# A change to a kernel

A Trainium2 kernel in raw Bass. Each change is traced through the code before it is run; then its result is given, and at the end why.

## The inputs

From the reference program:

~~~python
kernel_name = 'mk_sandwich_d1_jaxref_r4_ac2704'
_drawn_inputs = setup_inputs
def setup_inputs(seed: int=0):
    np.random.seed(seed)
    _w = jnp.asarray
    def _L0_attn_setup():
        import jax, jax.numpy as jnp
        import numpy as np
        DIM = 256
        HEADS = 16
        EPS = 1e-12
        key = jax.random.key(seed)
        ks = jax.random.split(key, 6)
        b, n, dim, h = (2, 512, DIM, HEADS)
        x = jax.random.normal(ks[0], (b, n, dim), dtype=jnp.float32)
        w_qkv = jax.random.normal(ks[1], (3 * dim, dim), dtype=jnp.float32) / np.sqrt(dim)
        w_out = jax.random.normal(ks[2], (dim, dim), dtype=jnp.float32) / np.sqrt(dim)
        b_out = jax.random.normal(ks[3], (dim,), dtype=jnp.float32) * 0.02
        norm_g = jnp.ones((1, h, 1, 1), dtype=jnp.float32)
        norm_b = jnp.zeros((1, h, 1, 1), dtype=jnp.float32)
        return {'x': x, 'w_qkv': w_qkv, 'w_out': w_out, 'b_out': b_out, 'norm_g': norm_g, 'norm_b': norm_b}
    _L0_attn_in = _L0_attn_setup()
    def _L0_ffn_setup():
        import jax, jax.numpy as jnp
        import numpy as np
        B, SEQ, DIM = (2, 1024, 256)
        E, S = (8, 128)
        HID = 4 * DIM
        SCALE = DIM ** 0.5
        def rmsnorm(x, gamma):
            n = jnp.linalg.norm(x, axis=-1, keepdims=True)
            return x / jnp.maximum(n, 1e-12) * SCALE * gamma
        key = jax.random.key(seed)
        ks = jax.random.split(key, 4)
        w_init = lambda k, shape: jax.random.normal(k, shape, dtype=jnp.float32) * 0.02
        return {'x': jax.random.normal(ks[0], (B, SEQ, DIM), dtype=jnp.float32), 'norm_gamma': jnp.ones((DIM,), jnp.float32), 'slot_norm_gamma': jnp.ones((DIM,), jnp.float32), 'slot_embeds': jax.random.normal(ks[1], (E, S, DIM), dtype=jnp.float32), 'w1': w_init(ks[2], (E, DIM, HID)), 'b1': jnp.zeros((E, HID), jnp.float32), 'w2': w_init(ks[3], (E, HID, DIM)), 'b2': jnp.zeros((E, DIM), jnp.float32)}
    _L0_ffn_in = _L0_ffn_setup()
    _d = {'L0_attn_x': _L0_attn_in['x'], 'L0_attn_w_qkv': _L0_attn_in['w_qkv'], 'L0_attn_w_out': _L0_attn_in['w_out'], 'L0_attn_b_out': _L0_attn_in['b_out'], 'L0_attn_norm_g': _L0_attn_in['norm_g'], 'L0_attn_norm_b': _L0_attn_in['norm_b'], 'L0_ffn_norm_gamma': _L0_ffn_in['norm_gamma'], 'L0_ffn_slot_norm_gamma': _L0_ffn_in['slot_norm_gamma'], 'L0_ffn_slot_embeds': _L0_ffn_in['slot_embeds'], 'L0_ffn_w1': _L0_ffn_in['w1'], 'L0_ffn_b1': _L0_ffn_in['b1'], 'L0_ffn_w2': _L0_ffn_in['w2'], 'L0_ffn_b2': _L0_ffn_in['b2']}
    _x0 = _d['L0_attn_x']
    _d['L0_attn_x'] = jax.random.normal(jax.random.fold_in(jax.random.key(seed), 1), (8, 512, 256), dtype=_x0.dtype)
    del _x0
    return _d
def setup_inputs(seed=0):
    import zlib
    import numpy as np
    out = dict(_drawn_inputs(seed))
    spreads = {'L0_attn_norm_g': (1.0, 0.2),
     'L0_attn_norm_b': (0.0, 0.1),
     'L0_ffn_norm_gamma': (1.0, 0.2),
     'L0_ffn_slot_norm_gamma': (1.0, 0.2),
     'L0_ffn_b1': (0.0, 0.1),
     'L0_ffn_b2': (0.0, 0.1)}
    factors = {'L0_attn_b_out': 4.533}
    for name, (base, spread) in spreads.items():
        noise = np.random.default_rng([zlib.crc32(name.encode()), seed]).standard_normal(out[name].shape)
        drawn = base * np.exp(spread * noise) if base else spread * noise
        out[name] = jnp.asarray(drawn.astype(out[name].dtype))
    for name, factor in factors.items():
        out[name] = (out[name] * factor).astype(out[name].dtype)
    return out
~~~

## The kernel

This version passes the check below. Parts that the changes do not touch are left out, as marked.

~~~python
from contextlib import ExitStack
import concourse.bass as bass
from concourse import mybir
from concourse.bass import ds
F32 = mybir.dt.float32
F32R = mybir.dt.float32r
ALU = mybir.AluOpType
ACT = mybir.ActivationFunctionType
AX = mybir.AxisListType
def attention_then_soft_moe(nc, x, wqkv_t, wout_t, bout, norm_g, norm_b, gamma, slot_gamma,
                            slots_in, w1, b1, w2, b2, identity, head_mask, head_pick, out):
    P = 128
    B, N, D = x.shape
    E, _, HID = w1.shape
    S = slots_in.shape[1]
    NT = N // P
    KD = D // P
    KH = HID // P
    HALVES = 2
    EH = E // HALVES
    BH = B // HALVES
    HALF = BH * S
    DZ = D + 2
    HPT = head_pick.shape[1]
    RING = 4
    XRING = 4
    LN_EPS = 1e-5
    NORM_EPS = 1e-12
    ROOT_D = float(D) ** 0.5
    PASSES = [(0, 0), (0, 1), (1, 0)]
    assert S == P and N == 512 and D == 256 and B == 8 and E == 8 and HALF == 512
    x2_dram = nc.dram_tensor("x2_scratch", [B, N, D], F32, kind="Internal").ap()
    comb_dram = nc.dram_tensor("combine_scratch", [B, E, P, N], F32, kind="Internal").ap()
    def token_tiles(ap):
        return ap.rearrange("b (t p) d -> p (b t) d", p=P)
# ... lines 36 to 39 left out
    with ExitStack() as ctx:
        def sem(name):
            return ctx.enter_context(nc.semaphore(name))
        def sb_in(scope):
            return lambda name, shape, dt=F32: scope.enter_context(nc.sbuf_tensor(name, shape, dt))
# ... lines 45 to 62 left out
        with ExitStack() as scope:
# ... lines 64 to 88 left out
            vb = sb("vb", [P, 2, KD])
            qT = sb("qT", [P, KD, N])
            qGq = sb("qGq", [P, KD, N])
            nrm = sb("nrm", [P, NT * KD * HPT])
# ... lines 93 to 137 left out
        bank = [ctx.enter_context(nc.psum_tensor(f"bank{i}", [P, 512], F32)) for i in range(8)]
# ... lines 139 to 172 left out
        gram_split = sem("gram_split")
        cw_in_psum = sem("cw_in_psum")
        cw_ready = sem("cw_ready")
        heads_in_psum = sem("heads_in_psum")
        sums_in_psum = sem("sums_in_psum")
        heads_ready = sem("heads_ready")
        qT_in_psum = sem("qT_in_psum")
        qT_ready = sem("qT_ready")
        gq_in_psum = sem("gq_in_psum")
        qGq_ready = sem("qGq_ready")
# ... lines 183 to 252 left out
        N_CONSTS = 9
        N_WEIGHTS = 2
        PAIRS = B // 2
        def attention_finished(eng):
            eng.wait_ge(x2_kept, B)
            eng.wait_ge(x2_stored, 16 * B)
            eng.wait_ge(snT_ready, KD * HALVES)
        def weights_finished(eng):
            eng.wait_ge(slots_ready, B * HALVES * KD)
            eng.wait_ge(comb_exp, B * E)
            for r in range(RING):
                eng.wait_ge(comb_stored[r], 16 * B * E // RING)
        def experts_finished(eng):
            eng.wait_ge(eo_steps, E * HALVES * KH)
            eng.wait_ge(eo_ready, E * HALVES)
        def alone(eng):
            eng.nop(nofuse=True)
        def x_rows(b, t, n):
            return xin[:, ds((b % XRING) * NT + t, n), :]
        def y_of(b):
            return y[:, ds(b % 2, 1)].rearrange("p a t d -> p (a t) d")
# ... lines 274 to 276 left out
            def load_x(b):
                sp.dma_start(xin[:, ds((b % XRING) * NT, NT), :], x_v[:, ds(b * NT, NT), :]).then_inc(x_loaded, 16)
# ... lines 279 to 290 left out
            sp.dma_start(sgam[:], slot_gamma).then_inc(consts_loaded, 16)
            sp.dma_start(se, slots_in.rearrange("e s d -> s e d")).then_inc(se_loaded, 16)
            sp.dma_start(b1_sb[:], b1).then_inc(consts_loaded, 16)
            sp.dma_start(b2_bc[:], b2.to_broadcast([P, E, D])).then_inc(consts_loaded, 16)
            def store_x2(b):
                sp.wait_ge(x2_ready, b + 1)
                sp.dma_start(x2_v[:, ds(b * NT, NT), :], proj[:]).then_inc(x2_stored, 16)
            for b in (2, 3):
                sp.wait_ge(x_loaded, 16 * b)
                load_x(b)
            with sp.Fori(4, B) as b:
                sp.wait_ge(x_loaded, 16 * b)
                alone(sp)
                store_x2(b - 4)
                load_x(b)
            with sp.Fori(B - 4, B) as b:
                store_x2(b)
            attention_finished(sp)
            def load_weights(e):
                sp.dma_start(w1_raw, w1_v[:, ds(e * KD, KD), :]).then_inc(w_loaded, 16)
                sp.dma_start(w2_raw, w2_v[:, ds(e * KH, KH), :]).then_inc(w_loaded, 16)
            def load_x2(b):
                sp.dma_start(x2[:], x2_v[:, ds(b * NT, NT), :]).then_inc(x2_loaded, 16)
            def store_combine(b, m):
                sp.wait_ge(comb_exp, b * E + m + 1)
                sp.dma_start(comb_v[:, ds(b * E + m, 1), :], comb[:, m % RING:m % RING + 1, :])\
                    .then_inc(comb_stored[m % RING], 16)
            load_x2(0)
            sp.wait_ge(y_ready, 1)
            load_x2(1)
            load_weights(0)
            with sp.Fori(1, B - 1) as b:
                sp.wait_ge(y_ready, b + 1)
                load_x2(b + 1)
                for m in range(E):
                    store_combine(b - 1, m)
            for b in (B - 2, B - 1):
                for m in range(E):
                    store_combine(b, m)
            weights_finished(sp)
            with sp.Fori(1, E) as e:
                sp.wait_ge(w_split, 2 * e)
                load_weights(e)
            sp.wait_ge(w_split, 2 * E)
            def load_combine(b, u):
                sp.dma_start(comb_in[u], comb_v[:, ds(b * E, E), :]).then_inc(comb_loaded[u], 16)
            def load_residual(b, u):
                sp.dma_start(x2_d[:, u], x2_v[:, ds(b * NT, NT), :]).then_inc(x2d_loaded[u], 16)
            def store_out(b, u):
                sp.wait_ge(out_ready, b + 1)
                sp.dma_start(out_v[:, ds(b * NT, NT), :], mix[:, u]).then_inc(out_stored[u], 16)
            load_combine(0, 0)
            experts_finished(sp)
            load_combine(1, 1)
            for u in range(2):
                load_residual(u, u)
            with sp.Fori(0, PAIRS - 1) as it:
                for u in range(2):
                    sp.wait_ge(comb_split, (2 * it + u + 1) * E)
                    load_combine(2 * it + u + 2, u)
                    store_out(2 * it + u, u)
                    load_residual(2 * it + u + 2, u)
            for u in range(2):
                store_out(B - 2 + u, u)
            for u in range(2):
                sp.wait_ge(out_stored[u], 16 * PAIRS)
            sp.wait_ge(x2_stored, 16 * B)
            for r in range(RING):
                sp.wait_ge(comb_stored[r], 16 * B * E // RING)
        @block.gpsimd
        def _(pool):
            def add_x(b):
                pool.wait_ge(p_normed, b + 1)
                alone(pool)
                nc.gpsimd.tensor_tensor(proj[:], proj[:], x_rows(b, 0, NT), ALU.add).then_inc(x2_ready, 1)
            with pool.Fori(0, B) as b:
                add_x(b)
            attention_finished(pool)
            def normalise_dispatch(b, m):
                pool.wait_ge(disp_inv, b * E + m + 1)
                alone(pool)
                nc.gpsimd.tensor_scalar(disp[:, m % RING, :], disp[:, m % RING, :], rz_disp[:, m:m + 1], 1.0,
                                        ALU.mult, ALU.mult).then_inc(disp_normed, 1)
            def rest_of_y(b, k):
                pool.wait_ge(y_hi, b * KD + k + 1)
                alone(pool)
                cols = slice(k * P, (k + 1) * P)
                nc.gpsimd.tensor_tensor(y_r[:, 1, :, cols], y_of(b)[:, :, cols], y_r[:, 0, :, cols].bitcast(F32),
                                        ALU.subtract).then_inc(y_split, 1)
            def weights_of(b):
                for m in range(E):
                    if m in (4, 6):
                        rest_of_y(b, m // 2 - 2)
                    normalise_dispatch(b, m)
            with pool.Fori(0, B) as b:
                weights_of(b)
        @block.tensor
        def _(pe):
            pe.wait_ge(ident_loaded, 16)
            def transpose_xn(b, first):
                pe.wait_ge(xn_ready, b + 1)
                if not first:
                    pe.wait_ge(cw_ready, b)
                for k in range(KD):
                    for t in range(NT):
                        last = pe.transpose(bank[k][:, t * P:(t + 1) * P], xn[:, t, k * P:(k + 1) * P], ident[:])
                    last.then_inc(xnT_in_psum, 1)
            def gram_of_x(b, first):
                pe.wait_ge(xn_split, b + 1)
                if not first:
                    pe.wait_ge(heads_ready, b)
                steps = [(t, i, j) for t in range(NT) for i, j in PASSES]
                for m in range(KD):
                    for n, (t, i, j) in enumerate(steps):
                        last = pe.matmul(bank[2][:, m * D:(m + 1) * D], xn_r[:, i, t, m * P:(m + 1) * P],
                                         xn_r[:, j, t, :], start=(n == 0), stop=(n == len(steps) - 1))
                last.then_inc(gram_in_psum, 1)
            def gram_times_kv(b):
                pe.wait_ge(gram_split, b + 1)
                pe.wait_ge(attn_w_split, 1)
                pe.wait_ge(qT_ready, b + 1)
                steps = [(k, i, j) for k in range(KD) for i, j in PASSES]
                for m in range(KD):
                    for n, (k, i, j) in enumerate(steps):
                        last = pe.matmul(bank[m][:, :], gram_r[:, i, k, m * P:(m + 1) * P],
                                         wqkv_r[:, j, k, D:3 * D], start=(n == 0), stop=(n == len(steps) - 1))
                last.then_inc(cw_in_psum, 1)
            def head_products(b):
                pe.wait_ge(cw_ready, b + 1)
                for h in range(KD):
                    for k in range(KD):
                        both = cw[:, k, :].rearrange("p (a c) -> p a c", a=2)[:, :, h * P:(h + 1) * P]
                        last = pe.matmul(bank[2][:, h * D:(h + 1) * D].rearrange("p (a c) -> p a c", a=2),
                                         wqkvT[:, k, D + h * P:D + (h + 1) * P], both,
                                         start=(k == 0), stop=(k == KD - 1))
                last.then_inc(heads_in_psum, 1)
                for h in range(KD):
                    for k in range(KD):
                        last = pe.matmul(bank[3][:, h:h + 1],
                                         wqkvT[:, k, 2 * D + h * P:2 * D + (h + 1) * P], xsum[:, k:k + 1],
                                         start=(k == 0), stop=(k == KD - 1))
                last.then_inc(sums_in_psum, 1)
            def queries(b):
                pe.wait_ge(xnT_split, b + 1)
                pe.wait_ge(attn_w_split, 1)
                steps = [(k, i, j) for k in range(KD) for i, j in PASSES]
                for h in range(KD):
                    for n, (k, i, j) in enumerate(steps):
                        last = pe.matmul(bank[h][:, :], wqkv_r[:, i, k, h * P:(h + 1) * P], xnT_r[:, j, k, :],
                                         start=(n == 0), stop=(n == len(steps) - 1))
                last.then_inc(qT_in_psum, 1)
            def gram_times_q(b, first):
                pe.wait_ge(heads_ready, b + 1)
                if first:
                    pe.wait_ge(snT_ready, KD * HALVES)
                else:
                    pe.wait_ge(oT_split, b)
                for h in range(KD):
                    last = pe.matmul(bank[4 + h][:, :], heads[:, h, 0, :], qT[:, h, :], start=True, stop=True)
                last.then_inc(gq_in_psum, 1)
            def outputs(b, first):
                if not first:
                    pe.wait_ge(proj_ready, b)
                for t in range(NT):
                    for h in range(KD):
                        at = (t % 2) * D + h * P
                        last = pe.matmul(bank[6 + t // 2][:, at:at + P], qT[:, h, t * P:(t + 1) * P],
                                         heads[:, h, 1, :], start=True, stop=True)
                last.then_inc(o_in_psum, 1)
            def norms(b):
                pe.wait_ge(qGq_ready, b + 1)
                for t in range(NT):
                    for h in range(KD):
                        at = (t * KD + h) * HPT
                        last = pe.matmul(bank[3][:, at:at + HPT], qGq[:, h, t * P:(t + 1) * P], head_sel[:],
                                         start=True, stop=True)
                last.then_inc(norm_in_psum, 1)
            def transpose_o(b):
                pe.wait_ge(o_scaled, b + 1)
                for h in range(KD):
                    for t in range(NT):
                        last = pe.transpose(bank[4 + h][:, t * P:(t + 1) * P], o_tok[:, t, h * P:(h + 1) * P], ident[:])
                    last.then_inc(oT_in_psum, 1)
            def projection(b):
                pe.wait_ge(oT_split, b + 1)
                steps = [(h, i, j) for h in range(KD) for i, j in PASSES]
                for t in range(NT):
                    for n, (h, i, j) in enumerate(steps):
                        last = pe.matmul(bank[6 + t // 2][:, (t % 2) * D:(t % 2 + 1) * D],
                                         oT_r[:, i, h, t * P:(t + 1) * P], wout_r[:, j, h, :],
                                         start=(n == 0), stop=(n == len(steps) - 1))
                last.then_inc(proj_in_psum, 1)
            def transpose_slots():
                for h in range(HALVES):
                    pe.wait_ge(se_normed, h + 1)
                    for k in range(KD):
                        for e in range(EH):
                            last = pe.transpose(bank[4 + 2 * h + k][:, e * S:(e + 1) * S],
                                                se[:, h * EH + e, k * P:(k + 1) * P], ident[:])
                        last.then_inc(seT_in_psum, 1)
            def attention(b, front=True, back=True, first_back=False):
                if front:
                    transpose_xn(b, not back)
                    gram_of_x(b, not back)
                if back:
                    gram_times_q(b - 1, first_back)
                    outputs(b - 1, first_back)
                    norms(b - 1)
                if front:
                    queries(b)
                if back:
                    transpose_o(b - 1)
                if front:
                    gram_times_kv(b)
                if back:
                    projection(b - 1)
                if front:
                    head_products(b)
            attention(0, back=False)
            transpose_slots()
            pe.wait_ge(consts_loaded, 16 * N_CONSTS)
            attention(1, first_back=True)
            with pe.Fori(2, B) as b:
                attention(b)
            attention(B, front=False)
            attention_finished(pe)
            def transpose_y(b, u, first=False):
                pe.wait_ge(y_ready, b + 1)
                for k in range(KD):
                    if not first and k == 0:
                        pe.wait_ge(tok_min_ready, b - 1)
                    if not first and k == 1:
                        pe.wait_ge(comb_shifted, (b - 1) * E)
                    for t in range(NT):
                        last = pe.transpose(bank[6 + k][:, t * P:(t + 1) * P], y[:, u, t, k * P:(k + 1) * P], ident[:])
                    last.then_inc(yT_in_psum, 1)
            def logits(b, m, first):
                if m >= 2 or not first:
                    pe.wait_ge(logits_kept, b * E + m - 1)
                steps = [(k, i, j) for k in range(KD) for i, j in PASSES]
                for n, (k, i, j) in enumerate(steps):
                    if m == 0 and (i, j) == PASSES[0]:
                        pe.wait_ge(yT_ready, b * KD + k + 1)
                    last = pe.matmul(bank[m % 2][:, :], snT[:, i, k, m * S:(m + 1) * S], yT_r[:, j, k, :],
                                     start=(n == 0), stop=(n == len(steps) - 1))
                last.then_inc(logits_in_psum, 1)
            def transpose_dispatch(b, m, first=False):
                pe.wait_ge(disp_normed, b * E + m + 1)
                if m >= 2 or not first:
                    pe.wait_ge(disp_split, b * E + m - 1)
                for t in range(NT):
                    last = pe.transpose(bank[2 + m % 2][:, t * S:(t + 1) * S], disp[:, m % RING, t * P:(t + 1) * P],
                                        ident[:])
                last.then_inc(dispT_in_psum, 1)
            fill_steps = [(t, i, j) for t in range(NT) for i, j in PASSES]
            def fill_slots(b, h, k, part, first=False):
                if part == 0:
                    pe.wait_ge(disp_split, b * E + (h + 1) * EH)
                    pe.wait_ge(y_split, b * KD + k + 1)
                    if h > 0 or not first:
                        pe.wait_ge(slots_ready, (b * HALVES + h - 1) * KD + k + 1)
                n_part = len(fill_steps) // 2
                for n in range(part * n_part, (part + 1) * n_part):
                    t, i, j = fill_steps[n]
                    last = pe.matmul(bank[4 + k][:, :], y_r[:, i, t, k * P:(k + 1) * P], disp_r[:, j, h, t, :],
                                     start=(n == 0), stop=(n == len(fill_steps) - 1))
                if part == 1:
                    last.then_inc(slots_in_psum, 1)
            def transpose_min(b, last=False):
                pe.wait_ge(run_min_step, (b + 1) * (E - 1))
                if not last:
                    pe.wait_ge(yT_ready, (b + 1) * KD + 1)
                for t in range(NT):
                    done = pe.transpose(bank[6][:, t * P:(t + 1) * P], run_min[:, t * P:(t + 1) * P], ident[:])
                done.then_inc(min_in_psum, 1)
            def spread_shift(b, last=False):
                pe.wait_ge(diag_ready, (b + 1) * NT)
                if last:
                    pe.wait_ge(comb_shifted, b * E)
                else:
                    pe.wait_ge(yT_ready, (b + 2) * KD)
                pe.matmul(bank[7][:, :], ones_r[:], diag[:].rearrange("p t n -> p (t n)"), start=True, stop=True)\
                    .then_inc(shift_in_psum, 1)
            def leftover(b, m, first=False, last=False):
                if m == 0:
                    transpose_min(b, last)
                if m < 2:
                    transpose_dispatch(b, E - 2 + m, first)
                if m < 6:
                    h, k = divmod(m // 2 + 1, KD)
                    fill_slots(b, h, k, m % 2, first)
                if m == 0:
                    spread_shift(b, last)
            def weights_of(b, u, first=False, second=False, last=False):
                for m in range(E):
                    if m == E - 1 and not last:
                        transpose_y(b + 1, 1 - u, first)
                    logits(b, m, first)
                    if m >= 2:
                        transpose_dispatch(b, m - 2, first)
                    if not first:
                        leftover(b - 1, m, second)
                    if m >= 6:
                        fill_slots(b, 0, 0, m - 6, first)
            transpose_y(0, 0, first=True)
            weights_of(0, 0, first=True)
            weights_of(1, 1, second=True)
            with pe.Fori(1, B // 2 - 1) as it:
                for u in range(2):
                    weights_of(2 * it + u, u)
            weights_of(B - 2, 0)
            weights_of(B - 1, 1, last=True)
            for m in range(6):
                leftover(B - 1, m, last=True)
            weights_finished(pe)
            def hidden(e, q, i, first):
                f, j = divmod(i, KH)
                if i == 0:
                    pe.wait_ge(w_split, 2 * (e + 1))
                if j == 0:
                    pe.wait_ge(sl_split, e * HALVES + f + 1)
                if i >= RING or not first:
                    pe.wait_ge(h_act, e * HALVES * KH + i - RING + 1)
                steps = [(k, a, c) for k in range(KD) for a, c in PASSES]
                for n, (k, a, c) in enumerate(steps):
                    last = pe.matmul(bank[i % RING][:, :], w1_r[:, q, a, k, j * P:(j + 1) * P], sl_r[:, f, c, k, :],
                                     start=(n == 0), stop=(n == len(steps) - 1))
                last.then_inc(h_in_psum, 1)
            def expert_out(e, q, i, first=False):
                f, j = divmod(i, KH)
                pe.wait_ge(h_split, e * HALVES * KH + i + 1)
                if j == 0 and not first:
                    pe.wait_ge(eo_ready, (e - 1) * HALVES + f + 1)
                for c in range(BH):
                    for n, (a, w) in enumerate(PASSES):
                        last = pe.matmul(bank[4 + 2 * f + c // 2][:, (c % 2) * D:(c % 2 + 1) * D],
                                         act_r[:, i % RING, a, c * S:(c + 1) * S], w2_r[:, q, w, j, :],
                                         start=(j == 0 and n == 0 and c % 2 == 0), stop=(j == KH - 1 and n == 2),
                                         skip_group_check=True)
                last.then_inc(eo_steps, 1)
            def expert(e, q, first=False):
                for i in range(HALVES * KH):
                    hidden(e, q, i, first)
                    if i >= 2:
                        expert_out(e, q, i - 2, first)
                    elif not first:
                        expert_out(e - 1, 1 - q, HALVES * KH - 2 + i)
            expert(0, 0, first=True)
            with pe.Fori(0, E // 2 - 1) as it:
                expert(2 * it + 1, 1)
                expert(2 * it + 2, 0)
            expert(E - 1, 1)
            for i in range(2):
                expert_out(E - 1, 1, HALVES * KH - 2 + i)
            experts_finished(pe)
            def combine(b, u):
                pe.wait_ge(eor_split, b + 1)
                if not (isinstance(b, int) and b < 2):
                    pe.wait_ge(mix_ready, b - 1)
                for m in range(E):
                    pe.wait_ge(comb_split, b * E + m + 1)
                    for t in range(NT):
                        for n, (i, j) in enumerate(PASSES):
                            last = pe.matmul(bank[4 * u + t][:, 0:DZ], comb_r[:, m % RING, i, t * P:(t + 1) * P],
                                             eo_r[:, u, j, m, :], start=(m == 0 and n == 0),
                                             stop=(m == E - 1 and n == 2))
                    last.then_inc(comb_used, 1)
            pe.wait_ge(eo_padded, 2)
            combine(0, 0)
            combine(1, 1)
            with pe.Fori(1, PAIRS) as it:
                for u in range(2):
                    combine(2 * it + u, u)
        @block.scalar
        def _(sc):
            act_fn = nc.scalar.activation
            def norm_slots():
                sc.wait_ge(se_loaded, 16)
                for e in range(E):
                    if e:
                        sc.wait_ge(se_squared, e)
                    act_fn(se_sq[:], se[:, e, :], ACT.Square, bias=zero_col[:], accum_out=se_sum[:, e:e + 1])\
                        .then_inc(se_squared, 1)
                sc.wait_ge(se_squared, E)
                act_fn(se_scale[:], se_sum[:], ACT.Sqrt, bias=zero_col[:]).then_inc(se_rooted, 1)
            def round_slots():
                sc.wait_ge(se_step, 3)
                for h in range(HALVES):
                    for k in range(KD):
                        sc.wait_ge(seT_in_psum, h * KD + k + 1)
                        act_fn(snT[:, 0, k, h * EH * S:(h + 1) * EH * S], bank[4 + 2 * h + k][:, :], ACT.Copy,
                               scale=both_gam[:, k:k + 1]).then_inc(snT_hi, 1)
            def root_x(b):
                sc.wait_ge(x_aggr, b + 1)
                act_fn(rstd[:], mv[:, :, 1], ACT.Sqrt, bias=eps_ln[:]).then_inc(x_std, 1)
            def round_xn(b, first=False):
                sc.wait_ge(xn_ready, b + 1)
                if not first:
                    sc.wait_ge(gram_in_psum, b)
                act_fn(xn_r[:, 0], xn[:], ACT.Copy).then_inc(xn_hi, 1)
            def round_xnT(b, first):
                if not first:
                    sc.wait_ge(qT_in_psum, b)
                    sc.wait_ge(sums_in_psum, b)
                for k in range(KD):
                    sc.wait_ge(xnT_in_psum, b * KD + k + 1)
                    act_fn(xnT_r[:, 0, k, :], bank[k][:, :], ACT.Identity, bias=zero_col[:],
                           accum_out=xsum[:, k:k + 1]).then_inc(xnT_hi, 1)
            def round_gram(b, first):
                sc.wait_ge(gram_in_psum, b + 1)
                if not first:
                    sc.wait_ge(cw_in_psum, b)
                act_fn(gram_r[:, 0], bank[2][:, :].rearrange("p (k d) -> p k d", k=KD), ACT.Copy)\
                    .then_inc(gram_hi, 1)
            def keep_cw(b, first):
                sc.wait_ge(cw_in_psum, b + 1)
                if not first:
                    sc.wait_ge(heads_in_psum, b)
                for k in range(KD):
                    last = act_fn(cw[:, k, :], bank[k][:, :], ACT.Copy)
                last.then_inc(cw_ready, 1)
            def keep_qT(b, first):
                sc.wait_ge(qT_in_psum, b + 1)
                if not first:
                    sc.wait_ge(o_in_psum, b)
                    sc.wait_ge(qGq_ready, b)
                for h in range(KD):
                    last = act_fn(qT[:, h, :], bank[h][:, :], ACT.Copy)
                last.then_inc(qT_ready, 1)
            def root_norm(b):
                sc.wait_ge(norm_clamped, b + 1)
                act_fn(nrm[:], nrm[:], ACT.Sqrt, bias=zero_col[:]).then_inc(norm_rooted, 1)
            def round_oT(b, first):
                if not first:
                    sc.wait_ge(proj_in_psum, b)
                for h in range(KD):
                    sc.wait_ge(oT_in_psum, b * KD + h + 1)
                    alone(sc)
                    act_fn(oT_r[:, 0, h, :], bank[4 + h][:, :], ACT.Identity, bias=vb[:, ds(b % 2, 1), h:h + 1]
                           .rearrange("p a c -> p (a c)")).then_inc(oT_hi, 1)
            def root_proj(b):
                sc.wait_ge(p_aggr, b + 1)
                act_fn(rstd2[:], mv2[:, :, 1], ACT.Sqrt, bias=eps_ln[:]).then_inc(p_std, 1)
            def attention(b, front=True, following=True, back=True, end=True, first_back=False):
                if front:
                    round_xnT(b, not back)
                    round_gram(b, not back)
                if end:
                    root_proj(b - 2)
                if back:
                    root_norm(b - 1)
                if front:
                    keep_qT(b, not back)
                if back:
                    round_oT(b - 1, first_back)
                if front:
                    keep_cw(b, not back)
                if following:
                    root_x(b + 1)
                    round_xn(b + 1)
            sc.wait_ge(consts_set, 1)
            root_x(0)
            round_xn(0, first=True)
            sc.wait_ge(weights_loaded, 16 * N_WEIGHTS)
            act_fn(wqkv_r[:, 0], wqkvT[:], ACT.Copy)
            act_fn(wout_r[:, 0], woutT[:], ACT.Copy).then_inc(attn_w_hi, 1)
            attention(0, back=False, end=False)
            norm_slots()
            round_slots()
            attention(1, end=False, first_back=True)
            with sc.Fori(2, B - 1) as b:
                attention(b)
            attention(B - 1, following=False)
            attention(B, front=False, following=False)
            attention(B + 1, front=False, following=False, back=False)
            attention_finished(sc)
            act_fn(roots[:, 0, :], mv_x2[:, :, 1], ACT.Sqrt, bias=eps_ln[:])
            act_fn(roots[:, 1, :], mv_x2[:, :, 1], ACT.Sqrt, bias=zero_col[:]).then_inc(y_rooted, 1)
            def round_yT(b, first=False):
                for k in range(KD):
                    sc.wait_ge(yT_in_psum, b * KD + k + 1)
                    if k == 0 and not first:
                        sc.wait_ge(logits_in_psum, b * E)
                    act_fn(yT_r[:, 0, k, :], bank[6 + k][:, :], ACT.Copy).then_inc(yT_hi, 1)
            def round_y(b, k, first=False):
                if k == 0:
                    sc.wait_ge(y_ready, b + 1)
                if not first:
                    sc.wait_ge(slots_in_psum, (b * HALVES - 1) * KD + k + 1)
                cols = slice(k * P, (k + 1) * P)
                act_fn(y_r[:, 0, :, cols], y_of(b)[:, :, cols], ACT.Copy).then_inc(y_hi, 1)
            def exp_dispatch(b, m, first):
                sc.wait_ge(logits_kept, b * E + m + 1)
                if m >= RING or not first:
                    sc.wait_ge(dispT_in_psum, b * E + m - RING + 1)
                act_fn(disp[:, m % RING, :], neg_lt[:, m, :], ACT.Exp, bias=neg_max[:, m:m + 1], scale=-1.0,
                       accum_out=z_disp[:, m:m + 1]).then_inc(disp_exp, 1)
            def round_dispatch(b, m, first):
                sc.wait_ge(dispT_in_psum, b * E + m + 1)
                h = m // EH
                if m % EH == 0 and not first:
                    sc.wait_ge(slots_in_psum, ((b - 1) * HALVES + h + 1) * KD)
                act_fn(disp_r[:, 0, h, :, (m % EH) * S:(m % EH + 1) * S],
                       bank[2 + m % 2][:, :].rearrange("p (t s) -> p t s", t=NT), ACT.Copy).then_inc(disp_hi, 1)
            def keep_slots(b, h, k):
                sc.wait_ge(slots_in_psum, (b * HALVES + h) * KD + k + 1)
                alone(sc)
                dst = slots_eo[:, h * EH * HALVES:(h + 1) * EH * HALVES, :].rearrange("p (e f) n -> p e (f n)", f=HALVES)
                at = b * S + b // BH * (KD * HALF - BH * S) + k * HALF
                act_fn(dst[:, :, ds(at, S)], bank[4 + k][:, :].rearrange("p (e s) -> p e s", e=EH), ACT.Copy,
                       scale=gam[:, k:k + 1]).then_inc(slots_ready, 1)
            def exp_combine(b, m):
                sc.wait_ge(comb_shifted, b * E + m + 1)
                act_fn(comb[:, m % RING, :], comb[:, m % RING, :], ACT.Exp, bias=zero_col[:], scale=-1.0)\
                    .then_inc(comb_exp, 1)
            def weights_of(b, first=False, second=False, last=False):
                for m in range(E):
                    if m % 2 == 0 and not first:
                        h, k = divmod(m // 2, KD)
                        keep_slots(b - 1, h, k)
                    if m in (4, 6):
                        round_y(b, m // 2 - 2, first)
                    if m == E - 1 and not last:
                        round_yT(b + 1)
                    if m < 2 and not first:
                        round_dispatch(b - 1, E - 2 + m, second)
                    exp_dispatch(b, m, first)
                    if m >= 2:
                        round_dispatch(b, m - 2, first)
                    if not first:
                        exp_combine(b - 1, m)
            round_yT(0, first=True)
            weights_of(0, first=True)
            weights_of(1, second=True)
            with sc.Fori(2, B - 1) as b:
                weights_of(b)
            weights_of(B - 1, last=True)
            for m in range(E):
                if m % 2 == 0:
                    keep_slots(B - 1, *divmod(m // 2, KD))
                if m < 2:
                    round_dispatch(B - 1, E - 2 + m, False)
                exp_combine(B - 1, m)
            weights_finished(sc)
            def round_weights(e, q):
                sc.wait_ge(w_loaded, 32 * (e + 1))
                act_fn(w1_r[:, q, 0], w1_raw, ACT.Copy).then_inc(w_hi, 1)
                act_fn(w2_r[:, q, 0], w2_raw, ACT.Copy).then_inc(w_hi, 1)
            def activate(e, i, first):
                n = e * HALVES * KH + i
                sc.wait_ge(h_in_psum, n + 1)
                if i >= 2 or not first:
                    sc.wait_ge(h_split, n - 1)
                alone(sc)
                act_fn(act[:, i % 2, :], bank[i % RING][:, :], ACT.Gelu, bias=b1_sb[:, ds(e * KH + i % KH, 1)])\
                    .then_inc(h_act, 1)
                sc.wait_ge(h_act, n + 1)
                if i >= RING or not first:
                    sc.wait_ge(eo_steps, n - RING + 1)
                act_fn(act_r[:, i % RING, 0, :], act[:, i % 2, :], ACT.Copy).then_inc(h_hi, 1)
            def expert(e, q, first=False, last=False):
                for i in range(HALVES * KH):
                    activate(e, i, first)
                    if i == 6 and not last:
                        if not first:
                            sc.wait_ge(eo_steps, e * HALVES * KH)
                        round_weights(e + 1, 1 - q)
            round_weights(0, 0)
            expert(0, 0, first=True)
            with sc.Fori(0, E // 2 - 1) as it:
                expert(2 * it + 1, 1)
                expert(2 * it + 2, 0)
            expert(E - 1, 1, last=True)
            experts_finished(sc)
            def round_combine(b, u, m, first=False):
                if m == 0:
                    sc.wait_ge(comb_loaded[u], 16 * (b // 2 + 1))
                if m >= RING or not first:
                    sc.wait_ge(comb_used, b * E + m - RING + 1)
                act_fn(comb_r[:, m % RING, 0, :], comb_in[u][:, m, :], ACT.Copy).then_inc(comb_hi, 1)
            def keep_mix(b, u):
                sc.wait_ge(z_inv, b + 1)
                if not (isinstance(b, int) and b < 2):
                    sc.wait_ge(out_stored[u], 16 * (b // 2))
                for t in range(NT):
                    last = act_fn(mix[:, u, t, :], bank[4 * u + t][:, 0:D], ACT.Copy, scale=rz_d[:, u, t:t + 1])
                last.then_inc(mix_ready, 1)
            def root_mix(b, u):
                sc.wait_ge(m_aggr, b + 1)
                act_fn(rstd_d[:, u, :], mv_d[:, u, :, 1], ACT.Sqrt, bias=eps_ln[:]).then_inc(m_std, 1)
            def combine(b, u, first=False):
                for m in range(E):
                    round_combine(b, u, m, first)
                    if m == 2 and not first:
                        keep_mix(b - 1, 1 - u)
                    if m == 5 and not first:
                        root_mix(b - 1, 1 - u)
# ... lines 888 to 897 left out
        def _(dve):
# ... lines 899 to 917 left out
            def rest_of_slots():
                for h in range(HALVES):
                    for k in range(KD):
                        dve.wait_ge(snT_hi, h * KD + k + 1)
                        cols = slice(h * EH * S, (h + 1) * EH * S)
                        v.scalar_tensor_tensor(out=snT[:, 1, k, cols], in0=bank[4 + 2 * h + k][:, :],
                                               scalar=both_gam[:, k:k + 1], in1=snT[:, 0, k, cols].bitcast(F32),
                                               op0=ALU.mult, op1=ALU.subtract).then_inc(snT_ready, 1)
# ... lines 926 to 935 left out
            def invert_x_std(b):
                dve.wait_ge(x_std, b + 1)
                v.reciprocal(rstd[:], rstd[:]).then_inc(x_rstd, 1)
            def norm_x(b, first=False):
                dve.wait_ge(x_rstd, b + 1)
                if not first:
                    dve.wait_ge(xnT_in_psum, b * KD)
                    dve.wait_ge(xn_split, b)
                for t in range(NT):
                    last = v.tensor_scalar(xn[:, t:t + 1, :], x_rows(b, t, 1), mv[:, t, 0:1], rstd[:, t:t + 1],
                                           ALU.subtract, ALU.mult)
                last.then_inc(xn_ready, 1)
            def rest_of_xn(b):
                dve.wait_ge(xn_hi, b + 1)
                v.tensor_tensor(xn_r[:, 1], xn[:], xn_r[:, 0].bitcast(F32), ALU.subtract).then_inc(xn_split, 1)
            def rest_of_xnT(b):
                for k in range(KD):
                    dve.wait_ge(xnT_hi, b * KD + k + 1)
                    last = v.tensor_tensor(xnT_r[:, 1, k, :], bank[k][:, :], xnT_r[:, 0, k, :].bitcast(F32),
                                           ALU.subtract)
                last.then_inc(xnT_split, 1)
            def rest_of_gram(b):
                dve.wait_ge(gram_hi, b + 1)
                v.tensor_tensor(gram_r[:, 1], bank[2][:, :].rearrange("p (k d) -> p k d", k=KD),
                                gram_r[:, 0].bitcast(F32), ALU.subtract).then_inc(gram_split, 1)
# ... lines 961 to 971 left out
            def times_q(b):
                dve.wait_ge(gq_in_psum, b + 1)
                for h in range(KD):
                    last = v.tensor_tensor(qGq[:, h, :], bank[4 + h][:, :], qT[:, h, :], ALU.mult)
                last.then_inc(qGq_ready, 1)
            def clamp_norm(b):
                dve.wait_ge(norm_in_psum, b + 1)
                v.tensor_scalar(nrm[:], bank[3][:, 0:NT * KD * HPT], NORM_EPS * NORM_EPS, None, ALU.max)\
                    .then_inc(norm_clamped, 1)
# ... lines 981 to 992 left out
            def rest_of_oT(b):
                for h in range(KD):
                    dve.wait_ge(oT_hi, b * KD + h + 1)
                    alone(dve)
                    last = v.scalar_tensor_tensor(out=oT_r[:, 1, h, :], in0=bank[4 + h][:, :],
                                                  scalar=vb[:, ds(b % 2, 1), h:h + 1].rearrange("p a c -> p (a c)"),
                                                  in1=oT_r[:, 0, h, :].bitcast(F32),
                                                  op0=ALU.add, op1=ALU.subtract)
                last.then_inc(oT_split, 1)
# ... lines 1002 to 1021 left out
            def norm_proj(b):
                dve.wait_ge(p_std, b + 1)
                v.reciprocal(rstd2[:], rstd2[:]).then_inc(p_rstd, 1)
                dve.wait_ge(p_rstd, b + 1)
                for t in range(NT):
                    last = v.tensor_scalar(proj[:, t, :], proj[:, t, :], mv2[:, t, 0:1], rstd2[:, t:t + 1],
                                           ALU.subtract, ALU.mult)
                last.then_inc(p_normed, 1)
            def stats_of_x2(b):
# ... lines 1031 to 1040 left out
                v.tensor_copy(mv_x2[:, ds(b * NT, NT), :], mv3[:]).then_inc(x2_kept, 1)
            def attention(b, front=True, following=True, back=True, end=True, first_end=False):
                if end:
                    keep_proj(b - 2, first_end)
# ... lines 1045 to 1054 left out
                if back:
                    clamp_norm(b - 1)
                    scale_o(b - 1)
                if following:
                    stats_of_x(b + 1)
                if back:
                    rest_of_oT(b - 1)
                if following:
                    invert_x_std(b + 1)
                    norm_x(b + 1)
                if end:
                    stats_of_x2(b - 2)
                if following:
                    rest_of_xn(b + 1)
                if front:
# ... lines 1070 to 1084 left out
            with dve.Fori(3, B - 1) as b:
                attention(b)
            attention(B - 1, following=False)
            attention(B, front=False, following=False)
            attention(B + 1, front=False, following=False, back=False)
            attention_finished(dve)
            inv_dev, length = sc_parts[:, 0, :], sc_parts[:, 1, :]
# ... lines 1092 to 1113 left out
            def rest_of_yT(b, k):
                dve.wait_ge(yT_hi, b * KD + k + 1)
                v.tensor_tensor(yT_r[:, 1, k, :], bank[6 + k][:, :], yT_r[:, 0, k, :].bitcast(F32),
                                ALU.subtract).then_inc(yT_ready, 1)
            def keep_logits(b, m, first):
                dve.wait_ge(logits_in_psum, b * E + m + 1)
                if not first:
                    dve.wait_ge(disp_exp, (b - 1) * E + m + 1)
                    dve.wait_ge(comb_shifted, (b - 1) * E + m + 1)
                    dve.wait_ge(run_min_step, b * (E - 1))
                v.tensor_scalar(neg_lt[:, m, :], bank[m % 2][:, :], -1.0, None, ALU.mult, ALU.min,
                                accum_out=neg_max[:, m:m + 1]).then_inc(logits_kept, 1)
# ... lines 1126 to 1136 left out
            def shift_combine(b, m, first=False):
                if m == 0:
                    dve.wait_ge(shift_in_psum, b + 1)
                if m >= RING or not first:
                    dve.wait_ge(comb_stored[m % RING], 16 * (b * (E // RING) + m // RING))
                v.tensor_tensor(comb[:, m % RING, :], neg_lt[:, m, :], bank[7][:, :], ALU.subtract)\
                    .then_inc(comb_shifted, 1)
            def invert_sum(b, m):
                dve.wait_ge(disp_exp, b * E + m + 1)
                v.reciprocal(rz_disp[:, m:m + 1], z_disp[:, m:m + 1]).then_inc(disp_inv, 1)
            def rest_of_dispatch(b, m):
                dve.wait_ge(disp_hi, b * E + m + 1)
                h, cols = m // EH, slice((m % EH) * S, (m % EH + 1) * S)
                v.tensor_tensor(disp_r[:, 1, h, :, cols], bank[2 + m % 2][:, :].rearrange("p (t s) -> p t s", t=NT),
                                disp_r[:, 0, h, :, cols].bitcast(F32), ALU.subtract).then_inc(disp_split, 1)
# ... lines 1152 to 1200 left out
            def rest_of_weights(e, q):
                for n, (raw, parts) in enumerate(((w1_raw, w1_r), (w2_raw, w2_r))):
                    dve.wait_ge(w_hi, 2 * e + n + 1)
                    v.tensor_tensor(parts[:, q, 1], raw, parts[:, q, 0].bitcast(F32), ALU.subtract)\
                        .then_inc(w_split, 1)
            def split_slots(e, f, first=False):
                n = e * HALVES + f + 1
                if not first:
                    dve.wait_ge(h_in_psum, e * HALVES * KH - (HALVES - 1 - f) * KH)
                src = slots_eo[:, ds(e * HALVES + f, 1), :].rearrange("p a (k n) -> p (a k) n", k=KD)
                v.tensor_copy(sl_r[:, f, 0], src).then_inc(sl_hi, 1)
                dve.wait_ge(sl_hi, n)
                v.tensor_tensor(sl_r[:, f, 1], src, sl_r[:, f, 0].bitcast(F32), ALU.subtract).then_inc(sl_split, 1)
            def rest_of_act(e, i):
                n = e * HALVES * KH + i
                dve.wait_ge(h_hi, n + 1)
                v.tensor_tensor(act_r[:, i % RING, 1, :], act[:, i % 2, :], act_r[:, i % RING, 0, :].bitcast(F32),
                                ALU.subtract).then_inc(h_split, 1)
            def keep_eo(e, f):
                dve.wait_ge(eo_steps, (e * HALVES + f + 1) * KH)
                for c in range(BH // 2):
                    last = v.tensor_tensor(slots_eo[:, ds(e * HALVES + f, 1), c * 2 * D:(c + 1) * 2 * D]
                                           .rearrange("p a (c d) -> p (a c) d", d=D),
                                           bank[4 + 2 * f + c][:, :].rearrange("p (c d) -> p c d", d=D),
                                           b2_bc[:, ds(e, 1), :].to_broadcast([P, 2, D]), ALU.add)
                last.then_inc(eo_ready, 1)
# ... lines 1227 to 1251 left out
            def split_eo(b, u):
                if not (isinstance(b, int) and b < 2):
                    dve.wait_ge(comb_used, (b - 1) * E)
                src = slots_eo[:].rearrange("p (e f) n -> p e (f n)", f=HALVES)[:, :, ds(b * D, D)]
                v.tensor_copy(eo_r[:, u, 0, :, 0:D], src).then_inc(eor_hi, 1)
                dve.wait_ge(eor_hi, b + 1)
                v.tensor_tensor(eo_r[:, u, 1, :, 0:D], src, eo_r[:, u, 0, :, 0:D].bitcast(F32),
                                ALU.subtract).then_inc(eor_split, 1)
            def rest_of_combine(b, u, m):
                dve.wait_ge(comb_hi, b * E + m + 1)
                v.tensor_tensor(comb_r[:, m % RING, 1, :], comb_in[u][:, m, :], comb_r[:, m % RING, 0, :].bitcast(F32),
                                ALU.subtract).then_inc(comb_split, 1)
            def invert_z(b, u):
                dve.wait_ge(comb_used, (b + 1) * E)
                for t in range(NT):
                    last = v.reciprocal(rz_d[:, u, t:t + 1], bank[4 * u + t][:, D:D + 1])
                last.then_inc(z_inv, 1)
# ... lines 1269 to 1308 left out
def kernel(L0_attn_x, L0_attn_w_qkv, L0_attn_w_out, L0_attn_b_out, L0_attn_norm_g, L0_attn_norm_b,
# ... lines 1310 to 1314 left out
    P = 128
    x = np.asarray(L0_attn_x)
    D = x.shape[2]
    heads = np.asarray(L0_attn_norm_g).size
    per_head = D // heads
    def by_row(a, rows):
        return np.ascontiguousarray(np.asarray(a).reshape(rows, P).T)
# ... lines 1322 to 1341 left out
    args = {k: nc.dram_tensor(f"in_{k}", a.shape, mybir.dt.from_np(a.dtype), kind="ExternalInput").ap()
            for k, a in arrays.items()}
    out = nc.dram_tensor("out_0", x.shape, F32, kind="ExternalOutput").ap()
# ... lines 1345 to 1348 left out
~~~

## The check

Each version is built for the chip and then run in the instruction-level simulator with its race detector on. The run must end, and the outputs must be finite and agree with the reference within bounds. A version can fail by a data race, a semaphore race, a deadlock, NaN or inf, wrong values, a read of memory that it has not written, or a refusal by the build. The simulator fills memory that was never written with NaN and refuses most reads of bytes that still belong to an earlier tile.

## Change 1, to the kernel above

~~~diff
--- before.py
+++ after.py
@@ -408,13 +408,13 @@
             def gram_times_kv(b):
                 pe.wait_ge(gram_split, b + 1)
                 pe.wait_ge(attn_w_split, 1)
-                pe.wait_ge(qT_ready, b + 1)
                 steps = [(k, i, j) for k in range(KD) for i, j in PASSES]
                 for m in range(KD):
+                    pe.wait_ge(qT_ready, b * KD + m + 1)
                     for n, (k, i, j) in enumerate(steps):
                         last = pe.matmul(bank[m][:, :], gram_r[:, i, k, m * P:(m + 1) * P],
                                          wqkv_r[:, j, k, D:3 * D], start=(n == 0), stop=(n == len(steps) - 1))
-                last.then_inc(cw_in_psum, 1)
+                    last.then_inc(cw_in_psum, 1)
             def head_products(b):
                 pe.wait_ge(cw_ready, b + 1)
                 for h in range(KD):
@@ -438,7 +438,7 @@
                     for n, (k, i, j) in enumerate(steps):
                         last = pe.matmul(bank[h][:, :], wqkv_r[:, i, k, h * P:(h + 1) * P], xnT_r[:, j, k, :],
                                          start=(n == 0), stop=(n == len(steps) - 1))
-                last.then_inc(qT_in_psum, 1)
+                    last.then_inc(qT_in_psum, 1)
             def gram_times_q(b, first):
                 pe.wait_ge(heads_ready, b + 1)
                 if first:
@@ -690,7 +690,7 @@
                 act_fn(xn_r[:, 0], xn[:], ACT.Copy).then_inc(xn_hi, 1)
             def round_xnT(b, first):
                 if not first:
-                    sc.wait_ge(qT_in_psum, b)
+                    sc.wait_ge(qT_in_psum, b * KD)
                     sc.wait_ge(sums_in_psum, b)
                 for k in range(KD):
                     sc.wait_ge(xnT_in_psum, b * KD + k + 1)
@@ -699,24 +699,23 @@
             def round_gram(b, first):
                 sc.wait_ge(gram_in_psum, b + 1)
                 if not first:
-                    sc.wait_ge(cw_in_psum, b)
+                    sc.wait_ge(cw_in_psum, b * KD)
                 act_fn(gram_r[:, 0], bank[2][:, :].rearrange("p (k d) -> p k d", k=KD), ACT.Copy)\
                     .then_inc(gram_hi, 1)
             def keep_cw(b, first):
-                sc.wait_ge(cw_in_psum, b + 1)
                 if not first:
                     sc.wait_ge(heads_in_psum, b)
                 for k in range(KD):
+                    sc.wait_ge(cw_in_psum, b * KD + k + 1)
                     last = act_fn(cw[:, k, :], bank[k][:, :], ACT.Copy)
                 last.then_inc(cw_ready, 1)
             def keep_qT(b, first):
-                sc.wait_ge(qT_in_psum, b + 1)
                 if not first:
                     sc.wait_ge(o_in_psum, b)
                     sc.wait_ge(qGq_ready, b)
                 for h in range(KD):
-                    last = act_fn(qT[:, h, :], bank[h][:, :], ACT.Copy)
-                last.then_inc(qT_ready, 1)
+                    sc.wait_ge(qT_in_psum, b * KD + h + 1)
+                    act_fn(qT[:, h, :], bank[h][:, :], ACT.Copy).then_inc(qT_ready, 1)
             def root_norm(b):
                 sc.wait_ge(norm_clamped, b + 1)
                 act_fn(nrm[:], nrm[:], ACT.Sqrt, bias=zero_col[:]).then_inc(norm_rooted, 1)
@@ -743,10 +742,11 @@
                     keep_qT(b, not back)
                 if back:
                     round_oT(b - 1, first_back)
+                if following:
+                    root_x(b + 1)
                 if front:
                     keep_cw(b, not back)
                 if following:
-                    root_x(b + 1)
                     round_xn(b + 1)
             sc.wait_ge(consts_set, 1)
             root_x(0)
~~~

### Trace

1. Hunks, in diff order.
 - `gram_times_kv`: the `qT_ready` wait moves into the m loop as `b * KD + m + 1`. `cw_in_psum` now rises once per m. It touches banks 0 and 1.
 - `queries`: `qT_in_psum` now rises once per h (banks 0 and 1).
 - `round_xnT`: the wait becomes `qT_in_psum >= b * KD` (guards `xnT_r`).
 - `round_gram`: the wait becomes `cw_in_psum >= b * KD` (guards `gram_r`).
 - `keep_cw`: `cw_in_psum` is waited for per k. `cw_ready` still rises once.
 - `keep_qT`: `qT_in_psum` is waited for per h, and `qT_ready` rises per h.
 - scalar `attention`: `root_x(b + 1)` moves in front of `keep_cw(b)` (touches `rstd`, `x_aggr`, `x_std`).
 No shape or allocation changes, and KD = 256 // 128 = 2.

2. Counts of `qT_in_psum`. `queries(b)` adds 2 per batch.
 - b = 0: `keep_qT` waits for 1, then 2.
 - b = 1: `round_xnT` waits for 2, which is all of `queries(0)`. `keep_qT` waits for 3, 4.
 - b = 4: 8, then 9 and 10.
 - b = 7: 14, then 15 and 16. The total is 8 * 2 = 16.
 One engine produces the increments in order, since the Trainium skill's PSUM page says matmuls start and complete in program order. Value 2b + 1 therefore always means bank 0 of batch b, and no other increment can meet that wait.

3. Counts of `qT_ready`. The `act_fn(qT[:, h, :], ...)` copies now give 2 per batch on ScalarE. `gram_times_kv` waits for 1 then 2 at b = 0, 9 then 10 at b = 4, and 15 then 16 at b = 7. The only printed consumer of `qT_ready` is this wait, and it is rescaled.

4. Counts of `cw_in_psum`. They go 1, 2 at b = 0 and 15, 16 at b = 7. `keep_cw` waits for 2b + 1 and 2b + 2. `round_gram(b)` waits for 2b, which means both matmul groups of batch b - 1 have finished with `gram_r`. The residual half, `gram_r[:, 1]`, is written by `rest_of_gram` after `gram_hi`, which follows that wait.

5. Does the early first group of `gram_times_kv` collide with the reads in `keep_qT`? At m = 0 the matmuls write `bank[0]` after `qT_ready >= 2b + 1`, the completion of the h = 0 copy out of bank 0. ScalarE may meanwhile read bank 1 at h = 1. These are different banks, so there is no PSUM collision. At m = 1 the PE waits for 2b + 2, so bank 1 has been read. The other readers of banks 0 and 1 are the `rest_of_xnT` subtractions. Those finished before `queries(b)`, which waits for `xnT_split >= b + 1`. Closed by the new per-m wait.

6. Does `keep_cw` at k = 0 collide with the PE? It reads bank 0 after 2b + 1, while the PE may write bank 1 at m = 1. Bank 0 is next written by `transpose_xn(b + 1)`, behind `pe.wait_ge(cw_ready, b)` with b one higher. `cw_ready` rises on the last copy, and ScalarE is strict FIFO, so both banks have been read by then. The k = 1 copy waits for 2b + 2, so it does not read bank 1 early. The buffer `cw` is rewritten only after `heads_in_psum >= b`, a wait that stays ahead of the loop.

7. Can `keep_qT` overwrite `qT` too early? The readers of batch b - 1 are `gram_times_q`, `outputs` and `times_q`. The waits `o_in_psum >= b` and `qGq_ready >= b` still precede both copies. `outputs(b - 1)` follows `gram_times_q(b - 1)` on the PE, so `o_in_psum` covers both. The order of the waits changes, but PE issues `outputs(b - 1)` before `queries(b)`, so no cycle arises.

8. Are later readers of `qT` covered? `gram_times_q(b)` and `outputs(b)` come after `gram_times_kv(b)` on the PE queue, whose m = 1 pass waited for 2b + 2. `times_q` waits for `gq_in_psum`, raised after those matmuls. All are ordered behind both copies.

9. Does `xnT_r` stay safe? `round_xnT(b)` waits for `qT_in_psum >= 2b` and `sums_in_psum >= b`. Its low part is written by `rest_of_xnT` only after `xnT_hi`, which follows those waits. `queries(b - 1)` is therefore complete, both halves.

10. Does the earlier `root_x(b + 1)` overwrite `rstd` while `norm_x(b)` reads it? ScalarE has by then run `keep_qT(b)`, which waited for `qT_in_psum`. `queries(b)` needed `xnT_split`, which needed the transposes of batch b, which waited for `xn_ready >= b + 1`, raised by the last instruction of `norm_x(b)`. The chain holds without `keep_cw`. On the producer side, `mv` is waited for through `x_aggr >= b + 2`. The left-out body of `stats_of_x` is not guessed at, but this wait is unchanged.

11. Can the move deadlock? ScalarE now holds `keep_cw(b)` until `x_aggr` reaches b + 2, from `stats_of_x(b + 1)` on VectorE. In VectorE's `attention`, the printed order is `clamp_norm`, `scale_o`, `stats_of_x(b + 1)`, `rest_of_oT(b - 1)`, `invert_x_std`, `norm_x`. What precedes `stats_of_x` needs `root_norm(b - 1)`, which ScalarE has already issued.
 Could VectorE wait for `heads_in_psum` of batch b before `stats_of_x`? That would need `keep_cw(b)` and would close a cycle. With `back` on, the PE runs `projection(b - 1)` before `head_products(b)`, and that projection waits for `oT_split` from `rest_of_oT(b - 1)`, which VectorE issues after `stats_of_x`. Such a wait would already have hung the passing version, so none stands there in the steady state. For b = 0 the same function is used; lines 1045 to 1054 are left out.

12. Does `stats_of_x(b + 1)` depend on x that cannot arrive? At b = 3 it needs `load_x(4)`, which follows `store_x2(0)`, which needs `p_normed >= 1`. ScalarE's `root_proj(b - 2)` handled batch 0 in trip b = 2. At b = 6 it needs `load_x(7)` behind batch 3, whose `root_proj` ran in trip 5. Neither needs `keep_cw(b)` of the same trip. At b = 7, `following=False` removes `root_x`.

13. Operands: every altered instruction keeps its access patterns. The additions are static waits or waits affine in the loop variable, the form `b * KD + k + 1` already used by `round_xnT`. `keep_heads`, `keep_proj` and `scale_o` are partly left out, so a wait there on a rescaled semaphore cannot be excluded.

14. Weighing. No printed wait keeps the old scale. The riskiest new access is the m = 0 write of bank 0 while ScalarE still reads bank 1, and `pe.wait_ge(qT_ready, b * KD + m + 1)` closes it. The moved `root_x` is ordered by the `xn_ready` chain and meets no cycle. The forecast is that the version passes.

Verdict before the run: it passes the check (chance of passing: 91 in 100).

### Result

The version passed the check.

## Why change 1 passed

A near version deadlocked:

~~~text
DeadlockException: Deadlock detected!
simulate(): machine quiescent with 49 timeline(s) still parked — deadlock:
  core 0 I-373: parked on SemWait { wait: SyncWait { sync_type: semaphore, id: 165, ant_name: Some("p_normed"), wait_mode: sem_ge_reg, wait_value: None, wait_reg: Some("Pool_tmp_370") }, receive_overhead_ns: 8 }
  core 0 I-4216: parked on SemWait { wait: SyncWait { sync_type: semaphore, id: 132, ant_name: Some("xn_ready"), wait_mode: sem_ge_imm, wait_value: Some(9), wait_reg: None }, receive_overhead_ns: 4 }
[cut]
~~~

From that version to this one:

~~~diff
--- before.py
+++ after.py
@@ -747,4 +747,5 @@
                 if front:
                     keep_cw(b, not back)
+                if following:
                     round_xn(b + 1)
             sc.wait_ge(consts_set, 1)
~~~

The place that could most easily have broken is the tail of the scalar `attention`. Moving `root_x(b + 1)` left the `if following:` above `round_xn(b + 1)` as the only guard keeping that call out of the last front pass.

`attention(B - 1, following=False)` runs with `front` true and b = 7. `round_xn(8)` would wait for `xn_ready >= 9`, but `norm_x` raises `xn_ready` once per batch, eight in all.

In the near version that guard is missing, so `round_xn` falls under `if front:` with `keep_cw`. The message names this wait: I-4216 parked on `xn_ready` with value 9. ScalarE then never starts `attention(B)`, whose `root_proj(6)` starts the last work on batch 6. `norm_proj(6)` waits for `p_std`, so `p_normed` can reach at most 6. The Pool wait in `add_x`, I-373, is likely stuck at 7; its value is in a register and not printed.

The deciding rule, a wait above the total its semaphore ever reaches never ends, comes from the code's counts and the message.

The rest of the change holds because each rescaled wait matches its producer: `qT_in_psum`, `qT_ready` and `cw_in_psum` each rise KD = 2 times per batch, and every printed consumer uses `b * KD`. The per-bank waits keep ScalarE and the PE on different banks.

On a chip. No chip run of this version is shown, and a pass in the simulator leaves that open.

The trace in hindsight. The forecast was right. Steps 2 to 4 decided it by counting 16 increments for each rescaled semaphore, with steps 5 and 6 on the banks and 10 and 11 on the moved `root_x`. No conclusion is false, but step 5 names only `rest_of_xnT` as the other reader of banks 0 and 1: `round_xnT` reads them too, ahead of `rest_of_xnT` through `xnT_hi`, and so does `keep_cw`, which step 6 covers. Step 12 says only that "`following=False` removes `root_x`" at b = 7; it never tests `round_xn(b + 1)`, the call that hung the near version, so the guard there was left unexamined. Step 11 rested on left-out lines: the front part of the vector `attention` and `scale_o`, and for b = 0 it stayed open. Step 13 left open a hidden wait on a rescaled semaphore. The pass shows that neither hangs this kernel in the simulator.

To carry over. When a call is moved out of a guarded block in a pipelined loop body, check that every call left behind keeps its guard, and run the last trip by hand against the semaphore's final count. When an increment moves into an inner loop, rescale each wait on it.
